# A change to a kernel

A Trainium2 kernel in raw Bass. Each change is traced through the code before it is run; then its result is given, and at the end why.

## The inputs

The reference program's inputs, by name, type and shape:

~~~text
x: float32 [3125, 256]
src: int32 [50000]
dst: int32 [50000]
L0_gnn_W1: float32 [256, 128]
L0_gnn_b1: float32 [128]
L0_gnn_W2: float32 [128, 64]
L0_gnn_b2: float32 [64]
L0_gnn_W3: float32 [64, 128]
L0_gnn_b3: float32 [128]
L0_gnn_W4: float32 [128, 256]
L0_gnn_b4: float32 [256]
L0_ffn_U_i: float32 [256, 256]
L0_ffn_V_i: float32 [256, 256]
L0_ffn_b_i: float32 [256]
L0_ffn_U_f: float32 [256, 256]
L0_ffn_V_f: float32 [256, 256]
L0_ffn_b_f: float32 [256]
L0_ffn_U_c: float32 [256, 256]
L0_ffn_V_c: float32 [256, 256]
L0_ffn_b_c: float32 [256]
L0_ffn_U_o: float32 [256, 256]
L0_ffn_V_o: float32 [256, 256]
L0_ffn_b_o: float32 [256]
L1_gnn_W_w: float32 [256, 256]
L1_gnn_W_b: float32 [256]
L1_gnn_a: float32 [256]
L1_ffn_router_w: float32 [8, 256]
L1_ffn_w1: float32 [8, 256, 256]
L1_ffn_b1: float32 [8, 256]
L1_ffn_w2: float32 [8, 256, 256]
L1_ffn_b2: float32 [8, 256]
~~~

## The kernel

This version passes the check below. Parts that the changes do not touch are left out, as marked.

~~~python
from contextlib import ExitStack
import concourse.bass as bass
from concourse import mybir
F32 = mybir.dt.float32
BF16 = mybir.dt.bfloat16
I32 = mybir.dt.int32
U32 = mybir.dt.uint32
ALU = mybir.AluOpType
ACT = mybir.ActivationFunctionType
AX_X = mybir.AxisListType.X
P = 128
NODES = 3125
D = 256
TILES = -(-NODES // P)
N = TILES * P
RING = 5
GROUPS = TILES // RING
# ... lines 18 to 20 left out
WIN = 4
EG = 7 * WIN
# ... lines 23 to 25 left out
STEPS = 8
SLOTS = 2 * STEPS
T_PAD = -(-NODES // SLOTS) * SLOTS
# ... lines 29 to 33 left out
class Chain:
    def __init__(self, eng, sem, k, i=0):
        self.eng, self.sem, self.k, self.i, self.n = eng, sem, k, i, 0
    def __call__(self, instruction):
        self.n += 1
        assert self.n <= self.k
        return instruction.then_inc(self.sem, 1)
    def wait(self):
        self.eng.wait_ge(self.sem, self.i * self.k + self.n)
    def end(self):
        assert self.n == self.k, (self.n, self.k)
# ... lines 45 to 59 left out
    def sem(self, name):
        self.sems.append(self.nc.alloc_semaphore(name=f"{self.name}_{name}"))
        return self.sems[-1]
# ... lines 63 to 66 left out
def rows_of(t, i):
    return t[bass.ds(i * P, P), :]
# ... lines 69 to 75 left out
def edges_phase(nc, io, dr):
    BW = WIN * P
    with Phase(nc, "ed") as ph:
# ... lines 79 to 97 left out
        scattered, own, hot_ready, hot_used = ph.sem("scattered"), ph.sem("own"), ph.sem("hot_ready"), ph.sem("hot_used")
# ... lines 99 to 122 left out
        def _(pool):
            nc.gpsimd.iota(iota_i[:, :], pattern=[[1, P]], base=0, channel_multiplier=0).then_inc(consts, 1)
            nc.gpsimd.iota(spare_i[:, :], pattern=[[0, EG // WIN], [P, WIN]], base=CELLS, channel_multiplier=1).then_inc(consts, 1)
            nc.gpsimd.memset(later[:, :, :], 0.0).then_inc(consts, 1)
            pool.wait_ge(consts, 3)
            nc.gpsimd.affine_select(out=later[:, :, :], in_=later[:, :, :], compare_op=ALU.is_gt, fill=-100.0,
                                    base=0, pattern=[[P, WIN], [-1, BW]], channel_multiplier=1).then_inc(consts, 1)
# ... lines 130 to 154 left out
        K = 9
        @block.vector
        def _(dve):
# ... lines 158 to 176 left out
            with dve.Fori(0, ENG) as g:
                ch = Chain(dve, own, K, g)
                at = bass.ds(g * EG, EG)
# ... lines 180 to 185 left out
                nc.vector.tensor_tensor(oh_lo[:, :, :], iota[:, :].unsqueeze(1).to_broadcast([P, EG, P]),
                                        lo[:, at].unsqueeze(2).to_broadcast([P, EG, P]), ALU.is_equal).then_inc(hot_ready, 1)
                nc.vector.tensor_tensor(oh_hi[:, :, :], iota[:, 0:TILES].unsqueeze(1).to_broadcast([P, EG, TILES]),
                                        hi[:, at].unsqueeze(2).to_broadcast([P, EG, TILES]), ALU.is_equal).then_inc(hot_ready, 1)
# ... lines 190 to 253 left out
def gcn_phase(nc, io, dr):
    LAYERS = ((128, "W2", 64, "b1"), (64, "W3", 128, "b2g"), (128, None, 128, "b3"), (128, "W4", D, None))
    with Phase(nc, "gc") as ph:
        cnt, hs = ph.sb("cnt", [P, RING, N]), ph.sb("hs", [P, TILES, P])
# ... lines 258 to 262 left out
        xin, res = ph.sb("xin", [P, RING, D]), ph.sb("res", [P, RING, D])
# ... lines 264 to 266 left out
        out_st = [ph.sem(f"out_st{u}") for u in range(RING)]
# ... lines 268 to 270 left out
        emptied, own, res_ready, res_free, passed = (ph.sem(n) for n in ("emptied", "own", "res_ready", "res_free", "passed"))
        block = ph.block()
        count = dr["count"][0:CELLS, :].rearrange("(s d) a -> s (d a)", d=N)
        at, W_at = 0, []
# ... lines 275 to 279 left out
        def _(sp):
# ... lines 281 to 283 left out
            with sp.Fori(0, len(LAYERS)) as layer:
                with sp.Fori(0, GROUPS) as i:
                    for u in range(RING):
                        sp.wait_ge(tile_used, layer * TILES + i * RING + u + 1)
                        sp.dma_start(cnt[:, u, :], rows_of(count, i * RING + u)).then_inc(cnt_in[u], 16)
            with sp.Fori(0, GROUPS) as i:
                for u in range(RING):
                    sp.wait_ge(res_ready, i * RING + u + 1)
                    sp.dma_start(xin[:, u, :], rows_of(io["x"], i * RING + u)).then_inc(x_in[u], 16)
        @block.gpsimd
        def _(pool):
            pool.dma_start(hs[:, :, :], dr["hs"].rearrange("(t p) f -> p t f", p=P)).then_inc(hs_in, 16)
# ... lines 296 to 301 left out
            pool.dma_start(brow[:, :], flat(io["b4"], D).to_broadcast([P, D])).then_inc(weights_in, 16)
            pool.sem_inc(res_free, 1)
            with pool.Fori(0, GROUPS) as i:
                for u in range(RING):
                    t = i * RING + u
                    pool.wait_ge(res_ready, t + 1 + RING)
                    pool.sem_inc(passed, 1)
                    pool.dma_start(rows_of(dr["x1"], t), res[:, u, :]).then_inc(out_st[u], 16)
                for u in range(RING):
                    pool.wait_ge(out_st[u], i * 16 + 16)
                pool.sem_inc(res_free, 1)
        @block.scalar
        def _(act):
# ... lines 315 to 318 left out
            for layer, (F, weight, Fo, bias) in enumerate(LAYERS):
                with act.Fori(0, GROUPS) as i:
                    for u in range(RING):
# ... lines 322 to 325 left out
                        act.sem_inc(passed, 1)
                        nc.scalar.activation(hs_slot[:, u, 0:F], hs[:, bass.ds(t, 1), 0:F].rearrange("p a f -> p (a f)"),
                                             ACT.Copy, scale=dcol[:, bass.ds(t, 1)]).then_inc(hs_ready, 1)
                act.wait_ge(scaled, (layer + 1) * len(COLS))
                with act.Fori(0, GROUPS) as i:
                    for u in range(RING):
                        t = i * RING + u
                        act.wait_ge(multiplied, t + layer * TILES + 1)
                        act.sem_inc(passed, 1)
                        nc.scalar.activation(y_slot[0:F, u, :], y[0:F, bass.ds(t * P, P)], ACT.Relu if bias else ACT.Copy,
                                             bias=b[0:F, layer:layer + 1] if bias else 0.0).then_inc(y_ready, 1)
        @block.tensor
        def _(pe):
# ... lines 339 to 343 left out
            for layer, (F, weight, Fo, bias) in enumerate(LAYERS):
# ... lines 345 to 348 left out
                with pe.Fori(0, GROUPS) as i:
                    for u in range(RING):
                        t = i * RING + u
                        pe.wait_ge(hs_ready, t + layer * TILES + 1)
                        nc.tensor.matmul(acc[0:F, bass.ds(t * P, P)], hs_slot[:, u, 0:F], ident[:, :],
                                         start=False, stop=False, skip_group_check=True)
                        pe.wait_ge(cnt_in[u], i * 16 + (layer * GROUPS * 16 + 16))
# ... lines 356 to 363 left out
                with pe.Fori(0, GROUPS) as i:
# ... lines 365 to 371 left out
        def _(dve):
# ... lines 373 to 375 left out
            dve.sem_inc(res_ready, RING)
            for layer, (F, weight, Fo, bias) in enumerate(LAYERS):
# ... lines 378 to 382 left out
                with dve.Fori(0, GROUPS) as i:
                    if layer == len(LAYERS) - 1:
                        ch = Chain(dve, own, RING, i)
                        dve.wait_ge(res_free, i + 1)
                    for u in range(RING):
                        t = i * RING + u
                        if layer < len(LAYERS) - 1:
                            dve.wait_ge(multiplied, t + layer * TILES + 1 + RING)
                            nc.vector.tensor_scalar(hs[:, bass.ds(t, 1), 0:Fo].rearrange("p a f -> p (a f)"),
                                                    products[u][:, 0:Fo], 1.0, None, ALU.mult).then_inc(emptied, 1)
                        else:
# ... lines 394 to 397 left out
                            nc.vector.tensor_tensor(res[:, u, :], products[u][:, 0:Fo], xin[:, u, :], ALU.add).then_inc(res_ready, 1)
                            dve.wait_ge(res_ready, t + 1 + RING)
                            dve.sem_inc(emptied, 1)
def norm_phase(nc, io, dr, name, xin_dram, n, kind):
    with Phase(nc, name) as ph:
        x, xn, xT = ph.sb("x", [P, RING, D]), ph.sb("xn", [P, RING, D]), ph.sb("xT", [P, RING, 2, P])
        stats, mv = ph.sb("stats", [P, RING, 6]), ph.sb("mv", [P, RING, 2])
        ve, rstd, nhalf = ph.sb("ve", [P, RING]), ph.sb("rstd", [P, RING]), ph.sb("nhalf", [P, RING])
        W, brow, res = ph.sb("W", [P, 2, n]), ph.sb("brow", [P, n]), ph.sb("res", [P, RING, max(n, D)])
        ident, made = transposer(nc, ph)
# ... lines 408 to 424 stand in the diff
            topf, ex = ph.sb("topf", [P, RING, E]), ph.sb("ex", [P, RING, E])
            lg, ssum, w12 = ph.sb("lg", [P, RING, E]), ph.sb("ssum", [P, RING]), ph.sb("w12", [P, RING, 2])
# ... lines 427 to 434 stand in the diff
        chunks = [(c, min(BANK, n - c)) for c in range(0, n, BANK)]
        consts = {"gcn": 1, "cell": 2, "gat": 3, "moe": 2}[kind]
        n_in = 256 if kind == "gat" else n
        @block.sync
        def _(sp):
            wname, bname = {"gcn": ("W1", None), "cell": ("U", "b"), "gat": ("Ww", "Wb"), "moe": ("rwT", None)}[kind]
# ... lines 441 to 443 left out
            if kind == "gat":
                sp.dma_start(arow[:, :], flat(io["a"], D).to_broadcast([P, D])).then_inc(const_in, 16)
            if kind == "moe":
                sp.dma_start(b2[:, :], io["b2"]).then_inc(const_in, 16)
            with sp.Fori(0, GROUPS) as i:
                for u in range(RING):
                    t = i * RING + u
                    sp.wait_ge(x_used, t + 1)
                    sp.dma_start(x[:, u, :], rows_of(xin_dram, t)).then_inc(x_in[u], 16)
            if kind == "gcn":
                sp.wait_ge(zeroed, (TILES + 1) * 16)
        @block.gpsimd
        def _(pool):
            make_identity(nc, pool, ident, made)
            nc.gpsimd.memset(nhalf[:, :], -0.5).then_inc(started, 1)
            if kind == "moe":
                nc.gpsimd.iota(iota_i[:, :], pattern=[[1, E]], base=0, channel_multiplier=0).then_inc(iota_ready, 1)
# ... lines 461 to 492 stand in the diff
            if kind == "gcn":
                act.wait_ge(zero_ready, 1)
                zero_matrix(act, dr["count"], zeros, zeroed, False)
            if kind == "gat":
                act.sem_inc(aux_done, RING)
            with act.Fori(0, GROUPS) as i:
                if kind == "moe":
                    act.wait_ge(res_free, i + 1)
                for u in range(RING):
                    t = i * RING + u
                    act.wait_ge(pt_ready, t + 1)
                    if u == 0:
                        act.wait_ge(prod_ready, t + RING)
                    nc.scalar.copy(xT[:, u, :, :].rearrange("p k n -> p (k n)"), pt[:, u % 2, 0:2 * P]).then_inc(xT_ready, 1)
                for u in range(RING):
                    t = i * RING + u
                    if kind == "gat":
                        act.wait_ge(aux_ready, t + 1)
                        if u == 0:
                            act.wait_ge(res_free, i + 1)
                        nc.scalar.copy(st[:, u, :], aux[0:4, u % 2, 0:P]).then_inc(aux_done, 1)
                if kind == "moe":
                    act.wait_ge(shifted, i + 1)
                    nc.scalar.activation(ex[:, :, :], top[:, :, :], ACT.Exp).then_inc(ex_ready, 1)
                    for u in range(RING):
                        t = i * RING + u
                        act.wait_ge(aux_ready, t + 1)
                        nc.scalar.copy(combT[:, u, :], aux[0:E, u % 2, 0:P]).then_inc(combT_ready, 1)
        @block.tensor
        def _(pe):
            pe.sem_inc(prod_ready, RING)
            pe.wait_ge(made, 2)
            pe.wait_ge(const_in, 16 * consts)
            if kind in ("gat", "cell"):
                pe.wait_ge(w_ready, 1)
            with pe.Fori(0, GROUPS) as i:
                for u in range(RING):
# ... lines 530 to 534 left out
                    last.then_inc(pt_ready, 1)
                for u in range(RING):
                    t = i * RING + u
                    pe.wait_ge(xT_ready, t + 1 + RING)
                    pe.wait_ge(lg_ready if kind == "moe" else res_ready, t - back(u, 2) + 1 + RING)
                    for c, (c0, w) in enumerate(chunks):
                        for k in range(2):
                            last = nc.tensor.matmul(prod[:, u % 2, c, 0:w], xT[:, u, k, :], W[:, k, c0:c0 + w],
                                                    start=(k == 0), stop=(k == 1))
                    last.then_inc(prod_ready, 1)
                if kind == "gat":
                    for u in range(RING):
                        t = i * RING + u
                        pe.wait_ge(aux_done, t - back(u, 2) + 1 + RING)
                        pe.wait_ge(res_ready, t + 1 + RING)
                        nc.tensor.transpose(aux[0:4, u % 2, 0:P], res[:, u, n_in:n_in + 4], ident[:, :]).then_inc(aux_ready, 1)
                if kind == "moe":
                    pe.wait_ge(comb_ready, i + 1)
                    for u in range(RING):
                        t = i * RING + u
                        if u >= 2:
                            pe.wait_ge(combT_ready, t - 1)
                        nc.tensor.transpose(aux[0:E, u % 2, 0:P], comb[:, u, :], ident[:, :]).then_inc(aux_ready, 1)
                    for u in range(RING):
                        t = i * RING + u
                        pe.wait_ge(combT_ready, t + 1)
                        if u >= 2:
# ... lines 562 to 568 stand in the diff
                nc.vector.memset(zeros[:, :], 0.0).then_inc(zero_ready, 1)
            dve.sem_inc(res_ready, RING)
            if kind == "moe":
                dve.sem_inc(lg_ready, RING)
                dve.wait_ge(iota_ready, 1)
                nc.vector.tensor_copy(iota[:, :], iota_i[:, :])
            dve.sem_inc(x_used, RING)
            dve.wait_ge(const_in, 16 * consts)
            if kind == "cell":
# ... lines 578 to 580 left out
                op.then_inc(w_ready, 1)
                dve.wait_ge(w_ready, 1)
            if kind == "gat":
                j = 0
                for half in range(2):
                    for h in range(2):
# ... lines 587 to 589 left out
                                out=junk[:, 0:P], in0=W[:, k, h * P:(h + 1) * P], in1=a_, scale=1.0, scalar=0.0,
                                op0=ALU.mult, op1=ALU.add, accum_out=W[:, k, n_in + j:n_in + j + 1])
                            dve.drain()
                        nc.vector.tensor_tensor_reduce(
                            out=junk[:, 0:P], in0=brow[:, h * P:(h + 1) * P], in1=a_, scale=1.0, scalar=0.0,
                            op0=ALU.mult, op1=ALU.add, accum_out=brow[:, n_in + j:n_in + j + 1])
# ... lines 596 to 603 stand in the diff
                ch.wait()
                dve.sem_inc(passed, 1)
                for u in range(RING):
                    ch(nc.vector.bn_aggr(mv[:, u, :], stats[:, u, :]))
                ch.wait()
                nc.vector.tensor_scalar_add(ve[:, :], mv[:, :, 1], EPS).then_inc(ve_ready, 1)
# ... lines 610 to 622 stand in the diff
                        t = i * RING + u
                        dve.wait_ge(prod_ready, t + 1 + RING)
                        ch(nc.vector.tensor_copy(lg[:, u, :], prod[:, u % 2, 0, 0:E]))
                        ch.wait()
                        dve.sem_inc(lg_ready, 1)
                        ch(nc.vector.max(top[:, u, :], lg[:, u, :]))
                        ch.wait()
                        dve.sem_inc(passed, 1)
# ... lines 631 to 652 left out
                    for r in range(2):
                        io8 = iota[:, :].unsqueeze(1).to_broadcast([P, RING, E])
                        dst = comb if r == 0 else eq
                        ch(nc.vector.tensor_tensor(dst[:, :, :], io8, topf[:, :, r:r + 1].to_broadcast([P, RING, E]), ALU.is_equal))
                        ch.wait()
                        ch(nc.vector.tensor_tensor(dst[:, :, :], dst[:, :, :], w12[:, :, r:r + 1].to_broadcast([P, RING, E]), ALU.mult))
                        ch.wait()
                    nc.vector.tensor_tensor(comb[:, :, :], comb[:, :, :], eq[:, :, :], ALU.add).then_inc(comb_ready, 1)
                    for u in range(RING):
                        t = i * RING + u
                        dve.wait_ge(xn_ready, t + 1)
                        ch(nc.vector.tensor_tensor(res[:, u, 0:D], xn[:, u, :], x[:, u, :], ALU.add))
                        ch.wait()
                        dve.sem_inc(x_used, 1)
                        dve.wait_ge(trow_ready, t + 1)
                        nc.vector.tensor_tensor(res[:, u, 0:D], prod[:, u % 2, 1, 0:D], res[:, u, 0:D], ALU.add).then_inc(res_ready, 1)
                else:
                    for u in range(RING):
                        t = i * RING + u
                        dve.wait_ge(prod_ready, t + 1 + RING)
                        if kind == "gcn":
                            nc.vector.tensor_scalar(res[:, u, :n], prod[:, u % 2, 0, 0:n], 1.0, None, ALU.mult).then_inc(res_ready, 1)
                        else:
                            for c, (c0, w) in enumerate(chunks):
                                last = nc.vector.tensor_tensor(res[:, u, c0:c0 + w], prod[:, u % 2, c, 0:w],
# ... lines 678 to 686 stand in the diff
        GT, OT = ph.sb("GT", [P, 128]), ph.sb("OT", [P, 64])
        AB, C = ph.sb("AB", [P, 2, 6]), ph.sb("C", [P, 6])
        A, B = AB[:, 0, :], AB[:, 1, :]
        O, Tc, H = ph.sb("O", [P, 2]), ph.sb("Tc", [P, 2]), ph.sb("H", [P, SLOTS, 2])
        warm, zero = ph.sb("warm", [P, BANK], BF16), ph.sb("zero", [P, 128])
        idxT, cnt, idx, val = ph.sb("idxT", [P, EB], U32), ph.sb("cnt", [P, EB]), ph.sb("idx", [P, EG], U32), ph.sb("val", [P, EG])
        zeros, zero_ready, zeroed = ph.sb("zeros", [P, N]), ph.sem("zero_ready"), ph.sem("zeroed")
        GI, OG, junk = ph.ps("GI", [P, 2, BANK]), ph.ps("OG", [P, 2, BANK]), ph.ps("junk", [P, BANK])
        V_in, gi_ready, o_ready, gt_ready, ot_ready, ig_ready, c_ready, tc_ready, h_ready, w_ready, V_ready = (
            ph.sem(k) for k in ("V_in", "gi_ready", "o_ready", "gt_ready", "ot_ready", "ig_ready", "c_ready",
                                "tc_ready", "h_ready", "w_ready", "V_ready"))
# ... lines 698 to 703 left out
        pre = dr["pre"][0:T_PAD, :].rearrange("(n u) c -> n (u c)", u=STEPS)
        @block.sync
        def _(sp):
            sp.dma_start(V[:, :, :], io["V"].rearrange("(k p) n -> p k n", p=P)).then_inc(V_in, 16)
            sp.wait_ge(cleared, 2)
            for b in range(2):
                sp.dma_start(stage[0:1, b, :], pre[b:b + 1, :]).then_inc(stage_in[b], 16)
            sp.dma_start(dr["hT"][:, T_PAD * 2:N * 2], zero[:, 0:(N - T_PAD) * 2]).then_inc(padded, 16)
            sp.wait_ge(padded, 16)
            def save(i, b):
                sp.wait_ge(h_ready, (i * 2 + b + 1) * STEPS + 1)
                sp.dma_start(dr["hT"][:, bass.ds((i * 2 + b) * (STEPS * 2), STEPS * 2)],
                             H[:, b * STEPS:(b + 1) * STEPS, :].rearrange("p t k -> p (t k)")).then_inc(saved[b], 16)
            with sp.Fori(0, LOOPS - 1) as i:
                for b in range(2):
                    sp.wait_ge(stage_used, i * 2 + b + 1)
                    sp.dma_start(stage[0:1, b, :], pre[bass.ds(i * 2 + b + 2, 1), :]).then_inc(stage_in[b], 16)
# ... lines 721 to 740 left out
        def _(dve):
            nc.vector.memset(first[:, :], 0.0)
# ... lines 743 to 750 left out
            nc.vector.memset(first[0:1, :], 1.0).then_inc(cleared, 1)
# ... lines 752 to 758 left out
            with dve.Fori(0, LOOPS) as i:
                for b in range(SLOTS):
# ... lines 761 to 772 left out
                    nc.vector.tensor_tensor(A[:, 1:6:4], H[:, b, :], C[:, 1:6:4], ALU.mult).then_inc(w_ready, 1)
        @block.tensor
        def _(pe):
# ... lines 776 to 779 left out
            with pe.Fori(0, LOOPS) as i:
                for b in range(SLOTS):
# ... lines 782 to 784 left out
                    for dst, c, w, _s in parts:
                        for q in range(4):
                            c0 = (b % STEPS) * 768 + q * G + c
                            last = nc.tensor.matmul(dst[32 * q:32 * q + 32, b % 2, 0:w], first[:, :],
# ... lines 789 to 792 left out
                    for _ in range(FILL):
# ... lines 794 to 805 left out
        def _(pool):
# ... lines 807 to 814 left out
            with pool.Fori(0, ENG) as g:
                at = bass.ds(g * EG, EG)
                nc.gpsimd.tensor_copy(idx[:, :], idxT[:, at]).then_inc(copied, 1)
                nc.gpsimd.tensor_copy(val[:, :], cnt[:, at]).then_inc(copied, 1)
# ... lines 819 to 827 left out
def add_phase(nc, io, dr):
    with Phase(nc, "ad") as ph:
        h, x, res = ph.sb("h", [P, RING, P, 2]), ph.sb("x", [P, RING, D]), ph.sb("res", [P, RING, D])
# ... lines 831 to 834 left out
        out_st = [ph.sem(f"out_st{u}") for u in range(RING)]
        h_used, res_ready, res_free, started = (ph.sem(n) for n in ("h_used", "res_ready", "res_free", "started"))
        block = ph.block()
        @block.sync
        def _(sp):
            with sp.Fori(0, GROUPS) as i:
                for u in range(RING):
# ... lines 842 to 845 left out
                    sp.wait_ge(res_ready, t + 1)
                    sp.dma_start(x[:, u, :], rows_of(dr["x1"], t)).then_inc(x_in[u], 16)
        @block.gpsimd
        def _(pool):
            make_identity(nc, pool, ident, made)
            pool.sem_inc(res_free, 1)
            with pool.Fori(0, GROUPS) as i:
                for u in range(RING):
                    t = i * RING + u
                    pool.wait_ge(res_ready, t + 1 + RING)
                    pool.sem_inc(started, 1)
                    pool.dma_start(rows_of(dr["x2"], t), res[:, u, :]).then_inc(out_st[u], 16)
                for u in range(RING):
                    pool.wait_ge(out_st[u], i * 16 + 16)
                pool.sem_inc(res_free, 1)
        @block.tensor
        def _(pe):
            pe.sem_inc(h_used, RING)
            pe.wait_ge(made, 2)
            with pe.Fori(0, GROUPS) as i:
                for u in range(RING):
                    t = i * RING + u
                    pe.wait_ge(res_ready, t + 1)
# ... lines 869 to 873 left out
        def _(dve):
            dve.sem_inc(res_ready, RING)
            with dve.Fori(0, GROUPS) as i:
                dve.wait_ge(res_free, i + 1)
                for u in range(RING):
# ... lines 879 to 886 left out
                    last.then_inc(res_ready, 1)
def max_phase(nc, io, dr):
    with Phase(nc, "mx") as ph:
# ... lines 890 to 894 left out
        t_in, s_in, tile_used, masked, own, q_ready, stored, passed, big_ready = (
            ph.sem(n) for n in ("t_in", "s_in", "tile_used", "masked", "own", "q_ready", "stored", "passed", "big_ready"))
# ... lines 897 to 899 left out
        def _(sp):
            for h in range(2):
                sp.dma_start(trow[:, h, :], dr["st"][2 + h:3 + h, :].to_broadcast([P, N])).then_inc(t_in, 16)
            with nc.allow_non_contiguous_dma(reason="a vector of nodes to columns"):
                sp.dma_start(s[:, :, :], dr["wh"][:, 256:258].rearrange("(t p) h -> p t h", p=P)).then_inc(s_in, 16)
            with sp.Fori(0, GROUPS) as i:
                for u in range(RING):
                    t = i * RING + u
                    sp.wait_ge(tile_used, t + 1)
                    sp.dma_start(cnt[:, u, :], rows_of(count, t)).then_inc(cnt_in[u], 16)
# ... lines 910 to 922 left out
        def _(dve):
# ... lines 924 to 927 left out
            with dve.Fori(0, GROUPS) as i:
                ch = Chain(dve, own, 2 * RING + 1, i)
                for u in range(RING):
                    t = i * RING + u
                    dve.wait_ge(masked, t + 1)
                    dve.sem_inc(passed, 1)
                    for h in range(2):
# ... lines 935 to 938 left out
                        dve.sem_inc(passed, 1)
# ... lines 940 to 948 left out
def gat_phase(nc, io, dr):
    CH = RING * P
    F1 = P + 1
    with Phase(nc, "ga") as ph:
        ct, e = ph.sb("ct", [P, RING, CH]), ph.sb("e", [P, RING, 2, CH])
        wh = ph.sb("wh", [P, TILES, 2, F1])
        srow, qrow = ph.sb("srow", [P, 2, N]), ph.sb("qrow", [P, 2, N])
        t8, t2 = ph.sb("t8", [P, TILES, 2]), ph.sb("t2", [P, TILES, 2])
        xin, own_wh, res = ph.sb("xin", [P, RING, D]), ph.sb("own_wh", [P, RING, D]), ph.sb("res", [P, RING, D])
# ... lines 958 to 964 left out
        x_in, own, summed, acc_free, res_ready, stored, res_free, passed, ones_ready, own_free = (
            ph.sem(n) for n in ("x_in", "own", "summed", "acc_free", "res_ready", "stored", "res_free", "passed",
# ... lines 967 to 971 left out
        def _(sp):
            sp.dma_start(srow[:, :, :], dr["st"][0:2, :].unsqueeze(0).to_broadcast([P, 2, N])).then_inc(s_in, 16)
            with nc.allow_non_contiguous_dma(reason="a vector of nodes to columns"):
                sp.dma_start(t8[:, :, :], dr["wh"][:, 258:260].rearrange("(t p) h -> p t h", p=P)).then_inc(t_in, 16)
            sp.dma_start(qrow[:, :, :], dr["q"][0:2, :].unsqueeze(0).to_broadcast([P, 2, N])).then_inc(q_in, 16)
            with sp.Fori(0, GROUPS) as c:
                with sp.Fori(0, GROUPS) as i:
                    for u in range(RING):
                        sp.wait_ge(tile_used, c * TILES + i * RING + u + 1)
                        sp.dma_start(ct[:, u, :], rows_of(countT, i * RING + u)[:, bass.ds(c * CH, CH)]).then_inc(ct_in[u], 16)
        @block.gpsimd
        def _(pool):
            for h in range(2):
                pool.dma_start(wh[:, :, h, 0:P], dr["wh"][:, h * P:(h + 1) * P].rearrange("(t p) f -> p t f", p=P)).then_inc(wh_in, 16)
            pool.sem_inc(res_free, 1)
            pool.wait_ge(q_in, 16)
            with pool.Fori(0, GROUPS) as c:
                pool.wait_ge(own_free, c + 1)
                pool.sem_inc(passed, 1)
                pool.dma_start(xin[:, :, :], dr["x2"][bass.ds(c * CH, CH), :].rearrange("(k p) f -> p k f", p=P)).then_inc(x_in, 16)
                pool.dma_start(own_wh[:, :, :], dr["wh"][bass.ds(c * CH, CH), 0:D].rearrange("(k p) f -> p k f", p=P)).then_inc(x_in, 16)
                with pool.Fori(0, GROUPS) as i:
                    for u in range(RING):
                        for h in range(2):
                            pool.wait_ge(r_ready, (c * TILES + i * RING + u) * 2 + h + 1)
                            pool.sem_inc(passed, 1)
                            nc.gpsimd.tensor_tensor(e[:, u, h, :], e[:, u, h, :], qrow[:, h, bass.ds(c * CH, CH)], ALU.add)\
                                .then_inc(q_added, 1)
                pool.wait_ge(res_ready, c + 1)
                pool.sem_inc(passed, 1)
                pool.dma_start(dr["x3"][bass.ds(c * CH, CH), :].rearrange("(k p) f -> p k f", p=P), res[:, :, :]).then_inc(stored, 16)
                pool.wait_ge(stored, c * 16 + 16)
                pool.sem_inc(res_free, 1)
        @block.scalar
        def _(act):
            act.sem_inc(p_used, 2 * RING)
            act.wait_ge(scaled, 3)
            with act.Fori(0, GROUPS) as c:
                with act.Fori(0, GROUPS) as i:
                    for u in range(RING + 1):
                        if u < RING:
                            for h in range(2):
                                n = (c * TILES + i * RING + u) * 2 + h
                                act.wait_ge(p_used, n + 1)
                                act.sem_inc(passed, 1)
                                nc.scalar.activation(e[:, u, h, :], srow[:, h, bass.ds(c * CH, CH)], ACT.Relu,
                                                     bias=t8[:, bass.ds(i * RING + u, 1), h]).then_inc(r_ready, 1)
# ... lines 1019 to 1024 left out
        def _(dve):
            nc.vector.memset(zb[:, :], 0.0)
            nc.vector.memset(wh[:, :, :, P:F1], 1.0).then_inc(ones_ready, 1)
# ... lines 1028 to 1036 left out
            with dve.Fori(0, GROUPS) as c:
                with dve.Fori(0, GROUPS) as i:
                    for u in range(RING + 1):
# ... lines 1040 to 1045 left out
                        if u > 0:
                            dve.wait_ge(ct_in[u - 1], (c * GROUPS + i) * 16 + 16)
# ... lines 1048 to 1056 left out
                dve.sem_inc(passed, 1)
# ... lines 1058 to 1070 left out
                dve.wait_ge(res_free, c + 1)
# ... lines 1072 to 1075 left out
                last.then_inc(res_ready, 1)
                dve.wait_ge(res_ready, c + 1)
# ... lines 1078 to 1100 left out
def expert_phase(nc, io, dr, out):
    E, BL = 8, RING * P
    HALF = BL // 2
    with Phase(nc, "ex") as ph:
        w1, w2, be1 = ph.sb("w1", [P, E, 2, D]), ph.sb("w2", [P, E, 2, D]), ph.sb("be1", [P, E, 2])
        xT, g = ph.sb("xT", [P, 2, BL]), ph.sb("g", [P, 2, 2, BL])
        base, acc, comb = ph.sb("base", [P, RING, D]), ph.sb("acc", [P, RING, D]), ph.sb("comb", [P, RING, E])
# ... lines 1108 to 1110 left out
        xT_used, hid_ready, g_ready, g_used, y_ready, y_used, own, passed = (
            ph.sem(n) for n in ("xT_used", "hid_ready", "g_ready", "g_used", "y_ready", "y_used", "own", "passed"))
# ... lines 1113 to 1115 left out
        def _(sp):
# ... lines 1117 to 1120 left out
            with sp.Fori(0, GROUPS) as i:
                at = bass.ds(i * BL, BL)
                sp.wait_ge(xT_used, i + 1)
                sp.dma_start(xT[:, :, :], dr["xT"].rearrange("(k p) n -> p k n", p=P)[:, :, at]).then_inc(xT_in, 16)
                sp.wait_ge(y_used, i * E + 1)
                sp.dma_start(base[:, :, :], dr["base"][at, :].rearrange("(t p) f -> p t f", p=P)).then_inc(base_in, 16)
                sp.dma_start(comb[:, :, :], dr["comb"][at, :].rearrange("(t p) f -> p t f", p=P)).then_inc(comb_in, 16)
        @block.scalar
        def _(act):
            act.wait_ge(b_in, 16)
            act.sem_inc(g_used, 2)
            with act.Fori(0, GROUPS) as i:
# ... lines 1133 to 1139 left out
        def _(dve):
            dve.sem_inc(y_used, 1)
            dve.sem_inc(acc_free, 1)
            with dve.Fori(0, GROUPS) as i:
                ch = Chain(dve, own, E - 1, i)
# ... lines 1145 to 1147 left out
                for e in range(E):
# ... lines 1149 to 1151 left out
                    for j in range(RING):
                        before = base if e == 0 else acc
                        last = nc.vector.scalar_tensor_tensor(
                            acc[:, j, :], y[:, j // 2, (j % 2) * D:(j % 2 + 1) * D], comb[:, j, e:e + 1], before[:, j, :],
# ... lines 1156 to 1162 left out
                ch.end()
        @block.gpsimd
        def _(pool):
            with pool.Fori(0, GROUPS) as i:
                pool.wait_ge(y_used, i * E + E + 1)
                pool.sem_inc(passed, 1)
                pool.dma_start(out[bass.ds(i * BL, BL), :].rearrange("(t p) f -> p t f", p=P), acc[:, :, :]).then_inc(stored, 16)
# ... lines 1170 to 1172 left out
        def _(pe):
# ... lines 1174 to 1177 left out
            with pe.Fori(0, GROUPS) as i:
                for e in range(E + 1):
                    if e < E:
                        if e == 0:
                            pe.wait_ge(xT_in, i * 16 + 16)
                        for r, (m, n) in enumerate(parts):
                            pe.wait_ge(g_ready, (i * E + e) * 4 + r + 1)
                            for k in range(2):
                                last = nc.tensor.matmul(hid[:, r, 0:HALF], w1[:, e, k, m * P:(m + 1) * P],
                                                        xT[:, k, n * HALF:(n + 1) * HALF], start=(k == 0), stop=(k == 1))
# ... lines 1188 to 1191 left out
                    if e > 0:
                        pe.wait_ge(y_used, i * E + e)
                        pe.wait_ge(g_ready, (i * E + e) * 4 + 4)
                        for j in range(RING):
                            for k in range(2):
                                last = nc.tensor.matmul(y[:, j // 2, (j % 2) * D:(j % 2 + 1) * D],
# ... lines 1198 to 1202 left out
def build(nc, io, dr, out):
    phases = [
        lambda: norm_phase(nc, io, dr, "n1", io["x"], 128, "gcn"),
        lambda: edges_phase(nc, io, dr),
        lambda: gcn_phase(nc, io, dr),
        lambda: norm_phase(nc, io, dr, "n2", dr["x1"], 768, "cell"),
        lambda: scan_phase(nc, io, dr),
        lambda: add_phase(nc, io, dr),
        lambda: norm_phase(nc, io, dr, "n3", dr["x2"], 260, "gat"),
        lambda: max_phase(nc, io, dr),
        lambda: gat_phase(nc, io, dr),
        lambda: norm_phase(nc, io, dr, "n4", dr["x3"], 8, "moe"),
        lambda: expert_phase(nc, io, dr, out),
    ]
    for phase in phases:
        phase()
def kernel(**inputs):
    import numpy as np
    import concourse.bacc as bacc
    from concourse.bass_utils import run_bass_kernel_spmd as run
    a = {k: np.ascontiguousarray(v) for k, v in inputs.items()}
    arrays = {}
    x = np.zeros((N, D), a["x"].dtype)
    x[:NODES] = a["x"]
    arrays["x"] = x
    for name in ("src", "dst"):
# ... lines 1229 to 1236 left out
    def gates(kind):
        w = np.stack([a[f"L0_ffn_{kind}_{g}"] for g in "ico"], -2)
# ... lines 1239 to 1242 left out
    arrays["V"] = np.ascontiguousarray(gates("V").reshape(4, 2, 32, 768).swapaxes(0, 1).reshape(D, 768))
# ... lines 1244 to 1248 left out
    io = {k: nc.dram_tensor(k, v.shape, mybir.dt.from_np(v.dtype), kind="ExternalInput").ap() for k, v in arrays.items()}
    scratch = {"count": (CELLS + WIN * P, 1), "countT": (CELLS + WIN * P, 1), "idxT": (P, EB), "cnt": (P, EB), "dinv": (N,), "hs": (N, P),
               "x1": (N, D), "x2": (N, D), "x3": (N, D), "pre": (N, 768), "hT": (P, N * 2), "wh": (N, 260), "st": (4, N),
               "q": (2, N), "xT": (D, N), "base": (N, D), "comb": (N, 8)}
    dr = {k: nc.dram_tensor(f"s_{k}", s, U32 if k == "idxT" else F32).ap() for k, s in scratch.items()}
    out = nc.dram_tensor("out", (N, D), F32, kind="ExternalOutput").ap()
# ... lines 1255 to 1257 left out
~~~

## The check

Each version is built for the chip and then run in the instruction-level simulator with its race detector on. The run must end, and the outputs must be finite and agree with the reference within bounds. A version can fail by a data race, a semaphore race, a deadlock, NaN or inf, wrong values, a read of memory that it has not written, or a refusal by the build. The simulator fills memory that was never written with NaN and refuses most reads of bytes that still belong to an earlier tile. The race detector takes semaphore waits and drains, with what follows from them, as order. Queue order serves between TensorE's matmuls and transposes, except in the row-tile case below; on another engine it does not order a compute instruction's write after an earlier compute instruction's read, whatever the distance. It also counts as data races, when nothing orders them, two engines on one PSUM bank and 32-partition quadrant, reads included; two matmuls from different row tiles of one tiling mode into one bank and quadrant; and two Pool instructions in which different Q7 cores both read or both write the same 16 partitions, the cores being counted from each operand's start partition. A wait on an engine's compute instruction covers its earlier compute instructions. Most reads of SBUF or PSUM bytes last written under another tensor's name are refused, padding included.

## Change 1, to the kernel above

~~~diff
--- before.py
+++ after.py
@@ -408,17 +408,17 @@
         pt, prod = ph.ps("pt", [P, 2, BANK]), ph.ps("prod", [P, 2, 2, BANK])
         aux = ph.ps("aux", [P, 2, BANK])
         x_in = [ph.sem(f"x_in{u}") for u in range(RING)]
-        out_st = [ph.sem(f"out_st{u}") for u in range(RING)]
+        out_st = ph.sem("out_st")
         (const_in, x_used, ve_ready, rstd_ready, xn_ready, pt_ready, xT_ready, prod_ready, res_ready, res_free,
-         started, own, w_ready, aux_ready, aux_done, trow_ready, passed) = (ph.sem(k) for k in (
+         started, own, own_f, w_ready, aux_ready, aux_done, trow_ready, passed) = (ph.sem(k) for k in (
              "const_in", "x_used", "ve_ready", "rstd_ready", "xn_ready", "pt_ready", "xT_ready", "prod_ready",
-             "res_ready", "res_free", "started", "own", "w_ready", "aux_ready", "aux_done", "trow_ready", "passed"))
+             "res_ready", "res_free", "started", "own", "own_f", "w_ready", "aux_ready", "aux_done", "trow_ready", "passed"))
         if kind == "gcn":
             zeros, zero_ready, zeroed = ph.sb("zeros", [P, N]), ph.sem("zero_ready"), ph.sem("zeroed")
         if kind == "gat":
             arow, wa, junk = ph.sb("arow", [P, D]), ph.sb("wa", [P, D]), ph.sb("junk", [P, D])
             st = ph.sb("st", [4, RING, P])
-            st_st = [ph.sem(f"st_st{u}") for u in range(RING)]
+            st_st = ph.sem("st_st")
         if kind == "moe":
             E = 8
             top, topi = ph.sb("top", [P, RING, E]), ph.sb("topi", [P, RING, E], U32)
@@ -427,8 +427,7 @@
             eq, comb = ph.sb("eq", [P, RING, E]), ph.sb("comb", [P, RING, E])
             iota_i, iota = ph.sb("iota_i", [P, E], I32), ph.sb("iota", [P, E])
             combT, b2 = ph.sb("combT", [E, RING, P]), ph.sb("b2", [E, D])
-            xT_st = [ph.sem(f"xT_st{u}") for u in range(RING)]
-            comb_st = [ph.sem(f"comb_st{u}") for u in range(RING)]
+            xT_st, comb_st = ph.sem("xT_st"), ph.sem("comb_st")
             lg_ready, shifted, ex_ready, comb_ready, combT_ready, iota_ready = (
                 ph.sem(k) for k in ("lg_ready", "shifted", "ex_ready", "comb_ready", "combT_ready", "iota_ready"))
         block = ph.block()
@@ -461,32 +460,43 @@
             pool.sem_inc(res_free, 1)
             pool.wait_ge(started, 1)
             pool.sem_inc(rstd_ready, 1)
-            with pool.Fori(0, GROUPS) as i:
+            def root(i):
                 pool.wait_ge(ve_ready, i + 1)
                 nc.gpsimd.tensor_tensor(rstd[:, :], ve[:, :], nhalf[:, :], ALU.pow).then_inc(rstd_ready, 1)
-                for u in range(RING):
-                    t = i * RING + u
-                    pool.wait_ge(res_ready, t + 1 + RING)
+            def store(i):
+                at = bass.ds(i * (RING * P), RING * P)
+                dst = {"gcn": "hs", "cell": "pre", "gat": "wh", "moe": "base"}[kind]
+                w = D if kind == "moe" else n
+                size = 1 if kind == "cell" else RING
+                for u in range(0, RING, size):
+                    pool.wait_ge(res_ready, i * RING + u + size + RING)
                     pool.sem_inc(started, 1)
-                    dst = {"gcn": "hs", "cell": "pre", "gat": "wh", "moe": "base"}[kind]
-                    w = D if kind == "moe" else n
-                    pool.dma_start(rows_of(dr[dst], t)[:, 0:w], res[:, u, 0:w]).then_inc(out_st[u], 16)
-                    if kind == "gat":
-                        pool.wait_ge(aux_done, t + 1 + RING)
-                        pool.sem_inc(started, 1)
-                        pool.dma_start(dr["st"][:, bass.ds(t * P, P)], st[:, u, :]).then_inc(st_st[u], 16)
-                    if kind == "moe":
-                        pool.dma_start(dr["xT"].rearrange("(k p) n -> p k n", p=P)[:, :, bass.ds(t * P, P)],
-                                       xT[:, u, :, :]).then_inc(xT_st[u], 16)
-                        pool.dma_start(rows_of(dr["comb"], t), comb[:, u, :]).then_inc(comb_st[u], 16)
-                for u in range(RING):
-                    pool.wait_ge(out_st[u], i * 16 + 16)
-                    if kind == "gat":
-                        pool.wait_ge(st_st[u], i * 16 + 16)
-                    if kind == "moe":
-                        pool.wait_ge(xT_st[u], i * 16 + 16)
-                        pool.wait_ge(comb_st[u], i * 16 + 16)
+                    pool.dma_start(dr[dst][bass.ds(i * (RING * P) + u * P, size * P), 0:w].rearrange("(u p) f -> p u f", p=P),
+                                   res[:, u:u + size, 0:w]).then_inc(out_st, 16)
+                if kind == "gat":
+                    pool.wait_ge(aux_done, i * RING + 2 * RING)
+                    pool.sem_inc(started, 1)
+                    pool.dma_start(dr["st"][:, at], st[:, :, :].rearrange("p u n -> p (u n)")).then_inc(st_st, 16)
+                    pool.wait_ge(st_st, i * 16 + 16)
+                if kind == "moe":
+                    pool.dma_start(dr["comb"][at, :].rearrange("(u p) e -> p u e", p=P), comb[:, :, :]).then_inc(comb_st, 16)
+                    for k in range(2):
+                        pool.dma_start(dr["xT"][k * P:(k + 1) * P, at].rearrange("p (u n) -> p u n", n=P),
+                                       xT[:, :, k, :]).then_inc(xT_st, 16)
+                    pool.wait_ge(xT_st, i * 32 + 32)
+                    pool.wait_ge(comb_st, i * 16 + 16)
+                pool.wait_ge(out_st, (i + 1) * (RING // size) * 16)
                 pool.sem_inc(res_free, 1)
+            if kind == "moe":
+                with pool.Fori(0, GROUPS) as i:
+                    root(i)
+                    store(i)
+            else:
+                root(0)
+                with pool.Fori(0, GROUPS - 1) as i:
+                    root(i + 1)
+                    store(i)
+                store(GROUPS - 1)
         @block.scalar
         def _(act):
             act.sem_inc(xT_ready, RING)
@@ -562,7 +572,7 @@
                             pe.wait_ge(res_ready, t - 1 + RING)
                         nc.tensor.matmul(prod[:, u % 2, 1, 0:D], combT[:, u, :], b2[:, :], start=True, stop=True)\
                             .then_inc(trow_ready, 1)
-        K = 43 if kind == "moe" else 2 * RING
+        K = 33 if kind == "moe" else 0
         @block.vector
         def _(dve):
             if kind == "gcn":
@@ -596,8 +606,8 @@
                         dve.drain()
                         j += 1
                 nc.vector.memset(junk[:, :], 0.0).then_inc(w_ready, 1)
-            with dve.Fori(0, GROUPS) as i:
-                ch = Chain(dve, own, K, i)
+            def normalize(i, first):
+                ch = Chain(dve, own, 2 * RING, i)
                 for u in range(RING):
                     dve.wait_ge(x_in[u], i * 16 + 16)
                     ch(nc.vector.bn_stats(stats[:, u, :], x[:, u, :]))
@@ -610,13 +620,16 @@
                 dve.wait_ge(rstd_ready, i + 2)
                 for u in range(RING):
                     t = i * RING + u
-                    if u == 0:
-                        dve.wait_ge(prod_ready, t + RING)
+                    if u == 0 and not first:
+                        dve.wait_ge(pt_ready, t)
                     op = nc.vector.tensor_scalar(xn[:, u, :], x[:, u, :], mv[:, u, 0:1], rstd[:, u:u + 1],
                                                  ALU.subtract, ALU.mult).then_inc(xn_ready, 1)
                     if kind != "moe":
                         dve.wait_ge(xn_ready, t + 1)
                         dve.sem_inc(x_used, 1)
+                ch.end()
+            def finish(i):
+                ch = Chain(dve, own_f, K, i)
                 dve.wait_ge(res_free, i + 1)
                 if kind == "moe":
                     for u in range(RING):
@@ -678,9 +691,21 @@
                                                                brow[:, c0:c0 + w], ALU.add)
                             last.then_inc(res_ready, 1)
                 ch.end()
+            if kind == "moe":
+                normalize(0, True)
+                finish(0)
+                with dve.Fori(1, GROUPS) as i:
+                    normalize(i, False)
+                    finish(i)
+            else:
+                normalize(0, True)
+                with dve.Fori(0, GROUPS - 1) as i:
+                    normalize(i + 1, False)
+                    finish(i)
+                finish(GROUPS - 1)
 def scan_phase(nc, io, dr):
     G = 192
-    FILL, FW = 5, 64
+    FILL, FW = 16, 64
     with Phase(nc, "sc") as ph:
         V, stage = ph.sb("V", [P, 2, 768]), ph.sb("stage", [P, 2, STEPS * 768])
         first = ph.sb("first", [P, 32])
~~~

### Trace

1. Hunks in order.
 - Hunk 1 (norm_phase): `out_st` and `st_st` become single semaphores; `own_f` is added.
 - Hunk 2: `xT_st` and `comb_st` become single semaphores.
 - Hunk 3 (Pool): the loop is split into `root(i)` (pow into `rstd`) and `store(i)` (DMAs of `res`, `st`, `comb`, `xT`). For non-moe, root(i+1) runs before store(i).
 - Hunk 4: K is 33 or 0.
 - Hunk 5 (DVE): `normalize` takes `own` with K 2*RING, and its xn guard changes from `prod_ready` to `pt_ready`.
 - Hunk 6: `finish` uses `own_f`, and non-moe order becomes norm(i+1), finish(i). In scan_phase FILL goes from 5 to 16.

2. Sizes and trips. TILES is 25, RING 5, GROUPS 5. Non-moe DVE order is N0, [N1 F0], [N2 F1], [N3 F2], [N4 F3], F4. Pool order is R0, [R1 S0], [R2 S1], [R3 S2], [R4 S3], S4. Each group appears once in every list. The moe order is N0 F0, then `Fori(1, GROUPS)` with N, F for 1 to 4; Pool runs R, S for 0 to 4.

3. Can the first trips deadlock? N0 posts ve_ready 1. R0 waits for 1 and brings rstd_ready to 2 (one initial). N0 waits `rstd_ready, i + 2` = 2. N1 needs x_in 32; N0 already raised x_used per tile after `dve.wait_ge(xn_ready, t + 1)`, so the loads go. N1 posts ve_ready 2, R1 gives rstd_ready 3, and N1 waits 3. It then waits pt_ready 5, which needs only PE's group 0 transposes and ACT's copies that free pt. ACT's u=0 wait is prod_ready 5, met by PE's initial increment. F0 waits res_free 1, which Pool supplied up front. No cycle here.

4. Middle trip, i=2: N3 needs R3, and R3 stands behind S1. S1 needs res_ready 15, raised by F1, which DVE ran before N3. For gat it also needs aux_done `1*5 + 10` = 15. That takes PE's group 1 aux transposes (res of F1 present) and ACT's copies, whose u=0 wait is res_free 2, raised after S0. N3 waits pt_ready 15, the group 2 transposes. PE reaches these after the group 1 matmuls, and ACT's group 2 copies need prod_ready 15, which is group 1. Nothing waits for F2 or later, so the trip closes.

5. Last trip: N4 needs R4 behind S2, served by F2. F3 waits res_free 4 from S2; F4 waits 5 from S3; S4 waits `4*5+5+5` = 30 in res_ready = 5 initial + 25. For cell with size 1 the waits are 26 to 30. Exact.

6. May xn be overwritten while PE still reads it? The old guard was all matmuls of the previous group; the new line is `dve.wait_ge(pt_ready, t)`. For group 3 that is 15, and `last.then_inc(pt_ready, 1)` follows one tile's transposes, starting from 0. The matmuls read `xT[:, u, k, :]`, not xn, so transposes are the readers on PE. In moe, DVE also reads xn in `ch(nc.vector.tensor_tensor(res..., xn..., x...))`, followed at once by `ch.wait()`. The missing wait in the first group has no earlier xn reader. Lines 530 to 534 are left out; their exact pt waits cannot be seen. Even so, PE has waited for every xT copy of group i before its matmuls, hence before the next transposes.

7. Small buffers while norm runs ahead:
 - `stats`: its readers, bn_aggr, are covered by `ch.wait()` before ve.
 - `mv` is read by the xn ops, each waited by xn_ready: in non-moe within normalize, in moe inside finish before x_used.
 - `ve` is read by pow; normalize waited for rstd_ready before the next write.
 - `rstd`: R(i+1) waits ve_ready i+2, posted after those xn waits. Two consecutive pows are ordered by the same round trip.
 - `x`: reloads wait x_used, and non-moe finish does not read x.

8. PSUM and xT. With transposes of group i+1 running beside F(i), do banks meet? `pt`, `prod` and `aux` take 2 + 4 + 2 banks, all separate. The matmul for u=0 of the next group waits res_ready `t - back(u, 2) + 1 + RING`, so DVE's reading of that slot is over. xT is rewritten by ACT only after prod_ready t+RING, and for moe also res_free i+1, after its store. Both hold.

9. res, st and comb reuse. F(i+1) waits res_free i+2, raised after `pool.wait_ge(out_st, ...)`. For gat S(i) first waited all aux_done, which implies PE has read `res`. The next ACT write of `st` waits the same res_free. Moe comb was read by PE before combT and trow, which DVE waited; its DMA is covered by comb_st.

10. Shared DMA semaphores. The Trainium skill's DMA page warns that with two transfers in flight on one semaphore, a partial threshold may pass before the first lands. Cell puts five on out_st, but waits only for 80, 160, ..., 400: full totals. Moe waits 32, 64, ... on xT_st, also full. Nothing of the next group is issued before the wait, so no partial count is used.

11. DMA readiness. The gathered store waits res_ready for five tiles. In moe the xT source was written by ACT; res_ready follows DVE's wait on prod_ready, which follows PE's on xT_ready. Comb is an earlier DVE write. For gat st the aux_done wait precedes its DMA.

12. Shapes: destination rows i*640+u*128, size*128, viewed p u f, against `res[:, u:u+size, 0:w]`: [128,5,128], [128,1,768], [128,5,260], [128,5,256]. xT: destination [128,5,128] against `xT[:, :, k, :]`, partition in dim 0 on the SBUF side, as the skill's DMA page requires. st: [4,640] both sides. comb: [128,5,8]. Last dims are contiguous; S4 ends at row 3200 = N. About 640 runs per DMA, the same form as gat_phase's x3 store.

13. Chains. Normalize makes 5 bn_stats and 5 bn_aggr, 10 = 2*RING. Moe finish keeps 43 − 10 = 33, starting at i*33 on own_f; lines 631 to 652 are hidden but go with the old total. Non-moe K is 0, no `wait()` is called, and `end()` sees 0 = 0. `normalize(i + 1, ...)` gives (i+1)*10+n, the right base.

14. FILL 16: `for _ in range(FILL)` has an unnamed index. The filler body is left out. If it sliced junk by the index it would pass 512 columns (16*64), but the name `_` speaks against that. Repeated TensorE writes from one row tile are ordered by queue. `FILL` is not printed in any semaphore count.

15. Weighing. No fault found in the order, counts or shapes. The riskiest new access is the early xn write for group i+1, closed by `dve.wait_ge(pt_ready, t)`; next is the shared out_st, closed by its full-total wait. What remains is the hidden filler and transpose lines. The forecast is a pass.

Verdict before the run: it passes the check (chance of passing: 86 in 100).

### Result

The version passed the check.

## Why change 1 passed

A near version deadlocked:

~~~text
DeadlockException: Deadlock detected!
simulate(): machine quiescent with 13 timeline(s) still parked — deadlock:
  Core 0: DVE waits for PL, PL waits for DVE.
  The program has branches, so an instruction said to be still to come may never run.
  Core 0: DVE is stuck at I-425 (RegisterAlu, just before kernel.py:615): n1_rstd_ready (Sem114) is 2 and must be >= 3. PL I-132 (TensorTensor, kernel.py:466) adds 1 on each pass of its loop, and PL is stuck in that loop at I-138.
[cut]
~~~

From that version to this one (the hunks that bear on the fault; 4 others are left out):

~~~diff
--- before.py
+++ after.py
@@ -462,30 +461,41 @@
             pool.wait_ge(started, 1)
             pool.sem_inc(rstd_ready, 1)
-            with pool.Fori(0, GROUPS) as i:
+            def root(i):
                 pool.wait_ge(ve_ready, i + 1)
                 nc.gpsimd.tensor_tensor(rstd[:, :], ve[:, :], nhalf[:, :], ALU.pow).then_inc(rstd_ready, 1)
-                for u in range(RING):
-                    t = i * RING + u
-                    pool.wait_ge(res_ready, t + 1 + RING)
+            def store(i):
+                at = bass.ds(i * (RING * P), RING * P)
+                dst = {"gcn": "hs", "cell": "pre", "gat": "wh", "moe": "base"}[kind]
+                w = D if kind == "moe" else n
+                size = 1 if kind == "cell" else RING
+                for u in range(0, RING, size):
+                    pool.wait_ge(res_ready, i * RING + u + size + RING)
                     pool.sem_inc(started, 1)
-                    dst = {"gcn": "hs", "cell": "pre", "gat": "wh", "moe": "base"}[kind]
-                    w = D if kind == "moe" else n
-                    pool.dma_start(rows_of(dr[dst], t)[:, 0:w], res[:, u, 0:w]).then_inc(out_st[u], 16)
-                    if kind == "gat":
-                        pool.wait_ge(aux_done, t + 1 + RING)
-                        pool.sem_inc(started, 1)
-                        pool.dma_start(dr["st"][:, bass.ds(t * P, P)], st[:, u, :]).then_inc(st_st[u], 16)
-                    if kind == "moe":
-                        pool.dma_start(dr["xT"].rearrange("(k p) n -> p k n", p=P)[:, :, bass.ds(t * P, P)],
-                                       xT[:, u, :, :]).then_inc(xT_st[u], 16)
-                        pool.dma_start(rows_of(dr["comb"], t), comb[:, u, :]).then_inc(comb_st[u], 16)
-                for u in range(RING):
-                    pool.wait_ge(out_st[u], i * 16 + 16)
-                    if kind == "gat":
-                        pool.wait_ge(st_st[u], i * 16 + 16)
-                    if kind == "moe":
-                        pool.wait_ge(xT_st[u], i * 16 + 16)
-                        pool.wait_ge(comb_st[u], i * 16 + 16)
+                    pool.dma_start(dr[dst][bass.ds(i * (RING * P) + u * P, size * P), 0:w].rearrange("(u p) f -> p u f", p=P),
+                                   res[:, u:u + size, 0:w]).then_inc(out_st, 16)
+                if kind == "gat":
+                    pool.wait_ge(aux_done, i * RING + 2 * RING)
+                    pool.sem_inc(started, 1)
+                    pool.dma_start(dr["st"][:, at], st[:, :, :].rearrange("p u n -> p (u n)")).then_inc(st_st, 16)
+                    pool.wait_ge(st_st, i * 16 + 16)
+                if kind == "moe":
+                    pool.dma_start(dr["comb"][at, :].rearrange("(u p) e -> p u e", p=P), comb[:, :, :]).then_inc(comb_st, 16)
+                    for k in range(2):
+                        pool.dma_start(dr["xT"][k * P:(k + 1) * P, at].rearrange("p (u n) -> p u n", n=P),
+                                       xT[:, :, k, :]).then_inc(xT_st, 16)
+                    pool.wait_ge(xT_st, i * 32 + 32)
+                    pool.wait_ge(comb_st, i * 16 + 16)
+                pool.wait_ge(out_st, (i + 1) * (RING // size) * 16)
                 pool.sem_inc(res_free, 1)
+            if kind == "moe":
+                with pool.Fori(0, GROUPS) as i:
+                    root(i)
+                    store(i)
+            else:
+                root(0)
+                with pool.Fori(0, GROUPS - 1) as i:
+                    root(i + 1)
+                    store(i)
+                store(GROUPS - 1)
         @block.scalar
         def _(act):
~~~

The easiest place to break is the Pool order once DVE runs one group ahead. Outside moe, DVE runs `normalize(0, True)`, then on its first trip `normalize(1)` before `finish(0)`. `normalize(1)` waits `rstd_ready, i + 2` = 3, and only `finish(0)` takes res_ready past its initial 5.

The near version kept one Pool loop: the pow, then the stores of the same group. After pow 0, rstd_ready is 2 (one initial increment plus one). Pool then waits `res_ready, t + 1 + RING` = 6, while DVE waits for 3 before it can reach `finish(0)`. The message prints that state: `n1_rstd_ready` is 2 and must be >= 3, with PL stuck in its loop at I-138. That I-138 is the res_ready wait is likely, since the cut message does not name it.

This version has `root(0)`, then `root(i + 1)` ahead of `store(i)`. Pow 1 needs only ve_ready 2, which DVE posts before its rstd wait, so rstd_ready reaches 3 and DVE goes on to `finish(0)`. In moe, DVE runs normalize and finish of one group in turn, which fits `root(i)`, `store(i)`.

The rule comes from the code's in-order streams and counts, and the message confirms it. A pass in the simulator settles nothing about the chip.

The trace in hindsight. The forecast was right. Steps 3 and 4 decided it: they walk the waits through R1 before S0 and R3 behind S1, though neither quotes `root(i + 1)` ahead of `store(i)`. Step 15 names the xn write as riskiest, where the near run shows the Pool order was.

Step 1, "Hunk 6 ... In scan_phase FILL goes from 5 to 16": the run order and FILL are in the seventh hunk, and the pt_ready guard given to hunk 5 is in the sixth.

Step 12, "About 640 runs per DMA": by the printed shapes a cell store has 128 rows and the st store 4; 640 fits the others.

Steps 6, 13 and 14 rested partly on left-out lines (transposes, moe chain calls, filler). The pass settles those doubts for the simulator.

To carry over. When one engine's loop is skewed to start group i+1 before finishing group i, check that each helper engine serves the early part of group i+1 before it waits for the late part of group i, counting the first trip's semaphores by hand.
